# A change to a kernel

A Trainium2 kernel in raw Bass. Each change is traced through the code before it is run; then its result is given, and at the end why.

## The inputs

From the reference program:

~~~python
kernel_name = 'mk_xattn_ffn_d2_seqx_r8_6bc5bf'
~~~

The reference program's inputs, by name, type and shape:

~~~text
x: float32 [16, 56, 128]
ctx_1024: float32 [16, 1500, 128]
L0_xattn_W_v: float32 [128, 128]
L0_xattn_W_k: float32 [128, 128]
L0_xattn_W_q: float32 [128, 128]
L0_xattn_W_o: float32 [128, 128]
L0_xattn_b_o: float32 [128]
L0_ffn_router_w: float32 [128, 8]
L0_ffn_router_b: float32 [8]
L0_ffn_routed_w1: float32 [8, 128, 64]
L0_ffn_routed_w3: float32 [8, 128, 64]
L0_ffn_routed_w2: float32 [8, 64, 128]
L0_ffn_shared_w1: float32 [2, 128, 64]
L0_ffn_shared_w3: float32 [2, 128, 64]
L0_ffn_shared_w2: float32 [2, 64, 128]
L1_xattn_ln_m_g: float32 [128]
L1_xattn_ln_m_b: float32 [128]
L1_xattn_ln_l_g: float32 [128]
L1_xattn_ln_l_b: float32 [128]
L1_xattn_Wq: float32 [128, 1024]
L1_xattn_Wkv: float32 [128, 2048]
L1_xattn_Wout: float32 [1024, 128]
L1_ffn_gate_w: float32 [8, 128]
L1_ffn_expert_bias: float32 [8]
L1_ffn_w_up: float32 [8, 512, 128]
L1_ffn_w_down: float32 [8, 128, 512]
~~~

## The kernel

This version passes the check below. Parts that the changes do not touch are left out, as marked.

~~~python
from contextlib import ExitStack
import concourse.bass as bass
from concourse import mybir
F32 = mybir.dt.float32
F32R = mybir.dt.float32r
BF16 = mybir.dt.bfloat16
U32 = mybir.dt.uint32
ALU = mybir.AluOpType
ACT = mybir.ActivationFunctionType
AX = mybir.AxisListType
B, NQ, D = 16, 56, 128
NCTX = 1500
KT, KP = 12, 125
HEADS = 16
NTOK = B * NQ
TT = NTOK // 128
HALF = NTOK // 2
HQ = HEADS * NQ
PAIR = 2 * NQ
NJ = HEADS // 2
CH = 500
NC = NCTX // CH
HD0, HD1 = 8, 64
GQ = 4 * NQ
VW = 4 * HD0 + 1
VPARTS = 2 * 4 * HD0 + 1
VPAD = 66
MT = HQ // 128
E0, HID0 = 8, 64
E1, I1 = 8, 512
LN_EPS = 1e-5
GATE_EPS = 1e-6
LAG = 2
PB = LAG + 1
SPLIT = (1, 3)
CONSTS = 128 + 4 + 2 + 8 + HEADS + VW
def at_least(eng, sem, count):
    if isinstance(count, int) and count <= 0:
        return
    eng.wait_ge(sem, count)
class Chain:
    def __init__(self, eng, sem):
        self.eng, self.sem, self.n, self.offset = eng, sem, 0, 0
    def link(self, ins):
        self.n += 1
        ins.then_inc(self.sem, 1)
        self.eng.wait_ge(self.sem, self.offset + self.n)
class Ring:
    def __init__(self, banks, names, full, free):
        self.banks, self.full, self.free = banks, full, free
        self.place = {name: k for k, name in enumerate(names)}
        n = len(banks)
        self.uses = [len(range(k, len(names), n)) for k in range(n)]
    def __call__(self, name, rounds=0):
        k = self.place[name]
        slot = k % len(self.banks)
        return self.banks[slot], self.full[slot], self.free[slot], rounds * self.uses[slot] + k // len(self.banks)
class StepRing:
    def __init__(self, banks, names, fin, second, full, free):
        self.banks, self.full, self.free = banks, full, free
        self.names, self.ends, self.second = names, fin, second
    def counts(self, name):
        k, bank = self.names.index(name), name in self.second
        same = [n for n in self.names if (n in self.second) == bank]
        before = [n for n in self.names[:k] if (n in self.second) == bank]
        return [sum(1 for n in group if (n in self.ends) == ends) for group in (same, before) for ends in (False, True)]
    def place(self, name, before):
        k = int(name in self.second)
        return self.banks[k], self.full[k], self.free[k], before
    def prep(self, name, b):
        P, F, p, f = self.counts(name)
        ends = 0 if isinstance(b, int) and b < 2 else F * (b - 2) + f
        return self.place(name, P * b + p + ends)
    def fin(self, name, b):
        P, F, p, f = self.counts(name)
        prepared = P * B if isinstance(b, int) and b > B - 3 else P * (b + 2) + p
        return self.place(name, prepared + F * b + f)
def woven(heavy, light, n):
    out = []
    for k, h in enumerate(heavy):
        out += [h] + light[n * k:n * k + n]
    return out + light[n * len(heavy):]
def batch_loop(eng, chain, step):
    step(0, 0)
    before = chain.n
    step(1, 1)
    start, stride = chain.n, 2 * (chain.n - before)
    with eng.Fori(1, B // 2 - 1) as i:
        chain.n, chain.offset = start, (i - 1) * stride
        step(2 * i, 0)
        step(2 * i + 1, 1)
    chain.n, chain.offset = start + (B // 2 - 2) * stride, 0
    step(B - 2, 0)
    step(B - 1, 1)
def spread(groups, pieces, weight):
    out, total, n = [], sum(weight(p) for p in pieces), len(groups)
    done, k = 0, 0
    for p in pieces:
        done += weight(p)
        while k < n and (k + 1) * total <= done * n:
            out += groups[k]
            k += 1
        out.append(p)
    return out + sum(groups[k:], [])
def weight(piece):
    kind, name = piece
    if name == ("row", 0):
        return 2
    return {"k": 1.5, "T": 1.5, "q": 1.5}.get(name[0], 1)
def build(nc, A, out):
    x_tok = A["x"].rearrange("b q d -> (b q) d").rearrange("(t p) d -> p t d", p=128)
    out_tok = out.rearrange("b q d -> (b q) d").rearrange("(t p) d -> p t d", p=128)
    ctx_rows = A["ctx_1024"].rearrange("b (p t) d -> b p t d", p=KP)
    with ExitStack() as outer:
        def tensor(stack, name, shape, dt=F32):
            return stack.enter_context(nc.sbuf_tensor(name, shape, dt))
        def sem(name):
            return outer.enter_context(nc.semaphore(name))
        def sems(name, n):
            return [sem(f"{name}{i}") for i in range(n)]
        ps = outer.enter_context(nc.psum_tensor("ps", [128, 8, 512], F32))
        cst = tensor(outer, "cst", [128, CONSTS])
        ident = cst[:, 0:128]
        group_mask = cst[:, 128:132]
        pair_mask = cst[:, 132:134]
        iota8 = cst[:, 134:142]
        head_mask = cst[:, 142:142 + HEADS]
        fold = cst[:, 142 + HEADS:CONSTS]
        ident_bf = tensor(outer, "ident_bf", [128, 128], BF16)
        x_nat = tensor(outer, "x_nat", [128, TT, D])
        h_nat = tensor(outer, "h_nat", [128, TT, D])
        hT = tensor(outer, "hT", [128, NTOK])
        stats = tensor(outer, "stats", [128, TT, 6])
        mv = tensor(outer, "mv", [128, TT, 2])
        rstd = tensor(outer, "rstd", [128, TT])
# ... lines 136 to 163 left out
def row_tiles(k):
    return range(0, 3) if k == 0 else range(2 * k + 1, 2 * k + 3)
def split_tiles(t):
    return sum(1 for i in range(t) if i % 4 in SPLIT)
def row_columns(k):
    return slice(128 * row_tiles(k).start, 128 * row_tiles(k).stop)
def transposed_tiles(h):
    return range(0, 4) if h == 0 else range(4, TT)
def phase_queries(nc, A, sem, sems, ps, T):
    cst, ident, ident_bf, x_nat, h_nat, hT, q_parts = (
        T[k] for k in "cst ident ident_bf x_nat h_nat hT q_parts".split())
# ... lines 175 to 178 left out
    wq3 = T["l0"].enter_context(nc.sbuf_tensor("wq3", [128, 4, 3, 32], F32))
    with nc.Block() as block:
        @block.sync
        def _(sp):
            sp.dma_start(cst[:], A["consts"]).then_inc(const_in, 16)
            sp.dma_start(x_nat[:], T["x_tok"]).then_inc(x_in, 16)
            sp.dma_start(T["wq0"][:], A["L0_xattn_W_q"]).then_inc(w0_in, 16)
            sp.dma_start(T["wk0"][:], A["L0_xattn_W_k"]).then_inc(w0_in, 16)
            sp.dma_start(T["wv0"][:], A["L0_xattn_W_v"]).then_inc(w0_in, 16)
# ... lines 188 to 209 left out
        def _(act):
            act.wait_ge(var_ready, 1)
            nc.scalar.activation(T["rstd"][:], T["rstd"][:], ACT.Sqrt).then_inc(root_done, 1)
            for k in range(8):
                g, h = k // 2, k % 2
                act.wait_ge(q_full, k + 3)
                nc.scalar.activation(q_parts[:, g, HALF * h:HALF * (h + 1)], ps[0:96, (2 + k) % 8, 0:HALF],
                                     ACT.Copy).then_inc(q_hi_ready, 1)
            for h in range(2):
                act.wait_ge(q_full, h + 11)
                nc.scalar.activation(T["qT"][:, HALF * h:HALF * (h + 1)], ps[:, 2 + h, 0:HALF], ACT.Copy)
# ... lines 221 to 238 left out
def phase_attention0(nc, A, sem, sems, ps, T, ctx_rows):
    ident, ident_bf, q_parts, AT0, ctx_mv = (T[k] for k in "ident ident_bf q_parts AT0 ctx_mv".split())
    SCALE = 1.0 / float(D) ** 0.5
    STACK = 12 * 16
    with ExitStack() as st:
        def sb(name, shape, dt=F32):
            return st.enter_context(nc.sbuf_tensor(name, shape, dt))
        ctx = [sb(f"a_ctx{s}", [KP, KT, D]) for s in range(2)]
        ctxT = sb("a_ctxT", [128, NCTX])
        k_hi = sb("a_k_hi", [128, NCTX], F32R)
        k_lo = sb("a_k_lo", [128, NCTX], F32R)
        k_bf = sb("a_k_bf", [128, NCTX], BF16)
        k_parts = [sb(f"a_k_parts{s}", [97, 4, NCTX], F32R) for s in range(2)]
        vals = [[sb(f"a_vals{s}{c}", [KP, KT // 4, 4, VPAD], F32R if c in SPLIT else F32) for c in range(4)]
                for s in range(2)]
        q_rows = [sb(f"a_q_rows{s}", [97, 4, 4, NQ], F32R) for s in range(2)]
        q_bf = sb("a_q_bf", [128, HQ], BF16)
        qT = T["qT"]
        mx = sb("a_mx", [128, MT, NC])
        negm = sb("a_negm", [128, MT], BF16)
        P = [sb(f"a_P{k}", [KP, 4, GQ]) for k in range(PB)]
        P_hi = [sb(f"a_P_hi{k}", [KP, 4, GQ], F32R) for k in range(PB)]
        P_lo = [sb(f"a_P_lo{k}", [KP, 4, GQ], F32R) for k in range(PB)]
        c_st = sb("a_c_st", [KP, KT, 6])
        c_mv = sb("a_c_mv", [KP, KT, 2])
        rden = sb("a_rden", [PAIR, NJ])
        o_T = sb("a_o_T", [VPARTS, HQ])
        o_sel = sb("a_o_sel", [PAIR, 4, 2, HD0])
        o_nat = sb("a_o_nat", [PAIR, 2 * NJ, HD0])
        ctx_in, k_stacked = sems("a_ctx_in", 2), sems("a_k_stacked", 2)
        ctx_measured = sem("a_ctx_measured")
        sp_turn = sem("a_sp_turn")
        aux_full, aux_free = sems("a_aux_full", 2), sems("a_aux_free", 2)
        k_bf_ready, q_ready, negm_ready, const_ready = (sem("a_" + n) for n in
                                                        "k_bf_ready q_ready negm_ready const_ready".split())
        s_full, exp_done = sems("a_s_full", 2), sems("a_exp_done", 2)
        lo_ready, v_hi_ready, pv_done, o_ready, o_free = (sem("a_" + n) for n in "lo_ready v_hi_ready pv_done o_ready o_free".split())
        own_v = sem("a_own_v")
        fin = [("o_nat",), ("oT",)]
        maxima = [("max", c, j) for c in range(NC) for j in range(MT)]
        rows = [("row", k) for k in range(3)]
        aux_names = [("o_nat",), ("ctxT", 0), ("k", 0), ("ctxT", 1), ("oT",)] \
            + woven([("k", 1), ("ctxT", 2), ("k", 2)] + [("v", c) for c in range(4)], maxima, 3) + rows
        names = [n for n in aux_names if n not in fin]
        aux = StepRing([6, 7], aux_names, fin, maxima + [("ctxT", 0), ("ctxT", 1), ("row", 1)], aux_full, aux_free)
        ring = aux.prep
        def order(b):
            first, last = isinstance(b, int) and b == 0, isinstance(b, int) and b == B - 1
            groups = []
            for t in range(KT):
                groups.append([("scores", t)])
                if t:
                    groups[-1].append(("part", t - 1))
                elif not first:
                    groups[-1].append(("late part", KT - 1))
                if t >= LAG:
                    groups += [[("weigh", (t - LAG, h))] for h in range(2)]
                elif not first:
                    groups += [[("late", (t + KT - LAG, h))] for h in range(2)]
            if not first:
                groups[3 * LAG - 1].append(("copy", None))
            rest = [("fin" if n in fin else "prepare", n) for n in aux_names if not (first if n in fin else last)]
            return sum(groups[:3 * LAG + 1], []) + spread(groups[3 * LAG + 1:-2], rest, weight) + sum(groups[-2:], [])
        with nc.Block() as block:
            @block.sync
            def _(sp):
                def load(b, s):
                    if not (isinstance(b, int) and b < 2):
                        bank, full, free, u = ring(("ctxT", NC - 1), b - 2)
                        sp.wait_ge(free, u + 1)
                        sp.sem_inc(sp_turn, 1)
                        sp.wait_ge(ctx_measured, b - 1)
                    sp.dma_start(ctx[s][:], ctx_rows[b]).then_inc(ctx_in[s], 16)
                def stack(b, s):
                    if not (isinstance(b, int) and b < 2):
                        sp.wait_ge(pv_done, KT * (b - 1))
                        sp.sem_inc(sp_turn, 1)
                    bank, full, free, u = ring(("k", NC - 1), b)
                    sp.wait_ge(free, u + 1)
                    for g in range(4):
                        for r, part in enumerate((k_hi, k_hi, k_lo)):
                            sp.dma_start(k_parts[s][32 * r:32 * r + 32, g, :].bitcast(F32),
                                         part[32 * g:32 * g + 32, :].bitcast(F32)).then_inc(k_stacked[s], 16)
                load(0, 0)
                load(1, 1)
# ... lines 324 to 333 left out
            def _(pool):
                for s in range(2):
                    for c in range(4):
                        if c not in SPLIT:
                            nc.gpsimd.memset(vals[s][c][:, :, :, 4 * HD0:VPARTS - 1], 0.0)
                        ones = vals[s][c][:, :, :, VPARTS - 1:]
                        nc.gpsimd.memset(ones.bitcast(F32) if c in SPLIT else ones, 1.0)
                nc.gpsimd.memset(o_nat[:, NJ:, :], 0.0).then_inc(const_ready, 1)
                def step(b, s):
                    at_least(pool, negm_ready, b)
                    nc.gpsimd.tensor_tensor(
                        q_bf[:].rearrange("p (h q) -> p h q", h=HEADS),
                        T["head_mask"].unsqueeze(2).broadcast_to((128, HEADS, NQ)),
                        qT[:, bass.ds(b * NQ, NQ)].unsqueeze(1).broadcast_to((128, HEADS, NQ)), ALU.mult)
                    at_least(pool, pv_done, KT * (b - 1))
                    for g in range(4):
                        last = nc.gpsimd.tensor_tensor(
                            q_rows[s][0:96, g], T["group_mask"][0:96].unsqueeze(2).broadcast_to((96, 4, NQ)),
                            q_parts[:, g, bass.ds(b * NQ, NQ)].bitcast(F32).unsqueeze(1).broadcast_to((96, 4, NQ)), ALU.mult)
                    last.then_inc(q_ready, 1)
# ... lines 354 to 359 left out
            def _(v):
                chain = Chain(v, own_v)
                def prepare(b, s, name):
                    kind, c = name[0:2]
                    bank, full, free, u = ring(name, b)
                    if kind == "ctxT":
                        if c == 0:
                            v.wait_ge(ctx_in[s], 8 * (b - s) + 16)
# ... lines 368 to 390 left out
                    elif kind == "max":
                        v.wait_ge(full, u + 1)
                        nc.vector.tensor_reduce(mx[:, name[2], c:c + 1], ps[:, bank, 0:CH], AX.X, ALU.max).then_inc(free, 1)
                        if name == ("max", NC - 1, MT - 1):
                            v.wait_ge(free, u + 1)
                            nc.vector.tensor_reduce(negm[:], mx[:], AX.X, ALU.max, negate=True).then_inc(negm_ready, 1)
                    else:
                        v.wait_ge(full, u + 1)
                        cols = row_columns(c)
                        nc.vector.tensor_copy(q_rows[s][96:97].rearrange("p g h q -> p (g h q)")[:, cols],
                                              ps[96:97, bank, 0:cols.stop - cols.start]).then_inc(free, 1)
                def finish(b, s):
                    bank, full, free, u = aux.fin(("o_nat",), b)
                    v.wait_ge(full, u + 1)
                    o = ps[0:PAIR, bank, 0:NJ * VW].rearrange("p (g a w) -> p g a w", g=4, a=2)
                    for a in range(2):
                        nc.vector.tensor_scalar(o_sel[:, :, a, :], o[:, :, a, 16 * a:16 * a + 8],
                                                T["pair_mask"][0:PAIR, 0:1], None, ALU.mult)
                    chain.link(nc.vector.reciprocal(rden[:].rearrange("p (g a) -> p g a", g=4), o[:, :, :, VW - 1]))
                    for a in range(2):
                        last = nc.vector.scalar_tensor_tensor(o_sel[:, :, a, :], o[:, :, a, 16 * a + 8:16 * a + 16],
                                                              T["pair_mask"][0:PAIR, 1:2], o_sel[:, :, a, :], ALU.mult, ALU.add)
                    last.then_inc(free, 1)
                    v.wait_ge(free, u + 1)
                    nc.vector.tensor_tensor(o_nat[:, 0:NJ, :], o_sel[:].rearrange("p g a d -> p (g a) d"),
                                            rden[:].unsqueeze(2).broadcast_to((PAIR, NJ, HD0)), ALU.mult).then_inc(o_ready, 1)
                def part(b, t):
                    if t % 4 not in SPLIT:
                        return
                    v.wait_ge(exp_done[t % 2], KT // 2 * b + t // 2 + 1)
                    nc.vector.tensor_tensor(P_lo[t % PB][:], P[t % PB][:], P_hi[t % PB][:].bitcast(F32),
                                            ALU.subtract).then_inc(lo_ready, 1)
                def step(b, s):
                    for kind, what in order(b):
                        if kind == "part":
                            part(b, what)
                        elif kind == "late part":
                            part(b - 1, what)
                        elif kind == "fin":
                            if what == ("o_nat",):
                                finish(b - 1, 1 - s)
                        elif kind == "prepare":
                            prepare(b + 1, 1 - s, what)
                for s in range(2):
                    nc.vector.memset(k_parts[s][96:97].bitcast(F32), 1.0).then_inc(const_ready, 1)
                for n in names:
                    prepare(0, 0, n)
                batch_loop(v, chain, step)
                part(B - 1, KT - 1)
                finish(B - 1, 1)
            @block.scalar
            def _(act):
                def prepare(b, s, name):
                    kind = name[0]
                    if kind not in ("ctxT", "k", "v"):
                        return
                    c = name[1]
                    bank, full, free, u = ring(name, b)
                    act.wait_ge(full, u + 1)
                    cols = slice(c * CH, (c + 1) * CH)
                    if kind == "ctxT":
                        nc.scalar.activation(ctxT[:, cols], ps[:, bank, 0:CH], ACT.Copy).then_inc(free, 1)
                    elif kind == "k":
                        if c == 0 and not (isinstance(b, int) and b == 0):
                            act.wait_ge(k_stacked[1 - s], STACK // 2 * (b - 2 + s) + STACK)
                        nc.scalar.activation(k_hi[:, cols], ps[:, bank, 0:CH], ACT.Copy)
                        nc.scalar.activation(k_bf[:, cols], ps[:, bank, 0:CH], ACT.Copy).then_inc(k_bf_ready, 1)
                    else:
                        nc.scalar.activation(
                            vals[s][c][:, :, :, 0:4 * HD0],
                            ps[0:KP, bank, 0:384].rearrange("p (t g w) -> p t g w", t=3, g=4),
                            ACT.Copy).then_inc(v_hi_ready if c in SPLIT else free, 1)
                def copy_out(b):
                    act.wait_ge(pv_done, KT * (b + 1))
                    nc.scalar.activation(o_T[:].rearrange("p (h c) -> p h c", h=2), ps[0:VPARTS, 4:6, 0:HALF],
                                         ACT.Copy).then_inc(o_free, 1)
                def finish(b):
                    bank, full, free, u = aux.fin(("oT",), b)
                    act.wait_ge(full, u + 1)
                    nc.scalar.activation(AT0[:, :, bass.ds(b * NQ, NQ)],
                                         ps[0:64, bank, 0:PAIR].rearrange("p (a q) -> p a q", a=2), ACT.Copy).then_inc(free, 1)
                def step(b, s):
                    for kind, what in order(b):
                        if kind == "scores":
                            t = what
                            scores = ps[0:KP, 2 * (t % 2):2 * (t % 2) + 2, 0:HALF]
                            at_least(act, pv_done, KT * b + t + 1 - PB)
                            act.wait_ge(s_full[t % 2], KT // 2 * b + t // 2 + 1)
                            if t % 4 in SPLIT:
                                nc.scalar.activation(P_hi[t % PB][:].rearrange("p (a g) c -> p a (g c)", a=2), scores,
                                                     ACT.Exp, scale=SCALE)
                            nc.scalar.activation(P[t % PB][:].rearrange("p (a g) c -> p a (g c)", a=2), scores,
                                                 ACT.Exp, scale=SCALE).then_inc(exp_done[t % 2], 1)
                        elif kind == "copy":
                            copy_out(b - 1)
                        elif kind == "fin":
                            if what == ("oT",):
                                finish(b - 1)
                        elif kind == "prepare":
                            prepare(b + 1, 1 - s, what)
                for n in names:
                    prepare(0, 0, n)
                batch_loop(act, Chain(act, None), step)
                copy_out(B - 1)
                finish(B - 1)
            @block.tensor
            def _(pe):
                def prepare(b, s, name):
                    kind = name[0]
                    bank, full, free, u = ring(name, b)
                    at_least(pe, free, u)
                    if kind == "ctxT":
                        c = name[1]
                        if c == 0:
# ... lines 505 to 508 left out
                    elif kind == "k":
                        c = name[1]
                        _, _, free_t, ut = ring(("ctxT", c), b)
                        pe.wait_ge(free_t, ut + 1)
                        last = nc.tensor.matmul(ps[:, bank, 0:CH], T["wk0"][:], ctxT[:, c * CH:(c + 1) * CH],
                                                start=True, stop=True)
                    elif kind == "v":
                        c = name[1]
                        for k in range(3):
                            last = nc.tensor.matmul(ps[0:KP, bank, 128 * k:128 * (k + 1)],
                                                    ctxT[:, (c + 4 * k) * KP:(c + 4 * k + 1) * KP], T["wv0"][:],
                                                    start=True, stop=True)
                    elif kind == "max":
# ... lines 522 to 525 left out
                        last = nc.tensor.matmul(ps[:, bank, 0:CH], q_bf[:, 128 * j:128 * (j + 1)],
                                                k_bf[:, c * CH:(c + 1) * CH], start=True, stop=True)
                    else:
                        if name[1] == 0:
                            pe.wait_ge(negm_ready, b + 1)
# ... lines 531 to 534 left out
                def finish(b, name):
                    bank, full, free, u = aux.fin(name, b)
                    pe.wait_ge(free, u)
                    if name == ("o_nat",):
                        pe.wait_ge(o_free, b + 1)
                        for j in range(NJ):
                            last = nc.tensor.matmul(ps[0:PAIR, bank, VW * j:VW * (j + 1)], o_T[:, PAIR * j:PAIR * (j + 1)],
                                                    T["fold"][0:VPARTS], start=True, stop=True)
                    else:
                        pe.wait_ge(o_ready, b + 1)
                        last = nc.tensor.transpose(ps[:, bank, 0:PAIR], o_nat[:].rearrange("p j d -> p (j d)"),
                                                   ident[0:PAIR, 0:PAIR])
                    last.then_inc(full, 1)
                def weigh(b, s, t, h):
                    if t == 0 and h == 0:
                        at_least(pe, o_free, b)
                    split = t % 4 in SPLIT
                    if h == 0 and split:
                        pe.wait_ge(lo_ready, KT // 4 * len(SPLIT) * b + split_tiles(t) + 1)
                    elif h == 0:
                        pe.wait_ge(exp_done[t % 2], KT // 2 * b + t // 2 + 1)
                    for a in range(2):
                        g = 2 * h + a
                        for n, probs in enumerate((P_hi, P_lo) if split else (P,)):
                            last = nc.tensor.matmul(ps[0:VPAD, 4 + h, GQ * a:GQ * (a + 1)], vals[s][t % 4][:, t // 4, g, :],
                                                    probs[t % PB][:, g, :], start=(t == 0 and a == 0 and n == 0),
# ... lines 561 to 563 left out
                def step(b, s):
                    for kind, what in order(b):
                        if kind == "scores":
                            t = what
                            if t == 0:
                                _, _, free, ur = ring(("row", 2), b)
                                pe.wait_ge(free, ur + 1)
                                pe.wait_ge(k_stacked[s], STACK // 2 * (b - s) + STACK)
                            at_least(pe, exp_done[t % 2], KT // 2 * b + t // 2)
                            for g in range(4):
                                last = nc.tensor.matmul(ps[0:KP, 2 * (t % 2) + g // 2, (g % 2) * GQ:(g % 2 + 1) * GQ],
                                                        k_parts[s][:, g, KP * t:KP * (t + 1)],
                                                        q_rows[s][:, g].rearrange("p h q -> p (h q)"), start=True, stop=True)
                            last.then_inc(s_full[t % 2], 1)
                        elif kind == "weigh":
                            weigh(b, s, *what)
                        elif kind == "late":
                            weigh(b - 1, 1 - s, *what)
                        elif kind == "fin":
                            finish(b - 1, what)
                        elif kind == "prepare":
                            prepare(b + 1, 1 - s, what)
# ... lines 586 to 594 left out
def phase_ffn0(nc, A, sem, sems, ps, T):
    ident, x_nat, h_nat, hT, AT0 = (T[k] for k in "ident x_nat h_nat hT AT0".split())
    EP = E0 // 2 + 1
    with ExitStack() as st:
        def sb(name, shape, dt=F32):
            return st.enter_context(nc.sbuf_tensor(name, shape, dt))
# ... lines 601 to 608 left out
        H = sb("f_H", [128, EP, NTOK])
# ... lines 610 to 713 left out
                def claim(name):
                    bank, fu, fr, u = ring(name)
                    at_least(pe, fr, u)
                    return bank, fu
# ... lines 718 to 758 left out
def phase_attention1(nc, A, sem, sems, ps, T, ctx_rows):
    ident, ident_bf, x_nat, h_nat, ctx_mv, AT1 = (T[k] for k in "ident ident_bf x_nat h_nat ctx_mv AT1".split())
    SCALE = float(HD1) ** -0.5
    INNER = HEADS * HD1
    NT = KT + 1
    with ExitStack() as st:
        def sb(name, shape, dt=F32, stack=st):
            return stack.enter_context(nc.sbuf_tensor(name, shape, dt))
# ... lines 767 to 771 left out
        with ExitStack() as pre:
# ... lines 773 to 775 left out
            M = [sb(f"b_M{i}", [128, 128], stack=pre) for i in range(2)]
# ... lines 777 to 785 left out
                def _(sp):
                    for k, n in enumerate(("ln_m_g", "ln_m_b", "ln_l_g", "ln_l_b")):
                        sp.dma_start(gb[:, k:k + 1], A["L1_xattn_" + n].rearrange("(p a) -> p a", a=1)).then_inc(gb_in, 16)
                    sp.dma_start(wkv_raw[:], A["L1_xattn_Wkv"]).then_inc(w_in, 16)
                    sp.dma_start(wq_raw[:], A["L1_xattn_Wq"]).then_inc(w_in, 16)
# ... lines 791 to 885 left out
        P = sb("b_P", [KP, 2, HALF])
# ... lines 887 to 889 left out
        U = [sb(f"b_U{i}", [128, HEADS, NQ]) for i in range(2)]
        rden = sb("b_rden", [NQ, HEADS])
        o_nat = sb("b_o_nat", [NQ, HEADS, HD1])
# ... lines 893 to 898 left out
        fin = [("Ul", h) for h in range(2)] + [("out", k) for k in range(4)] + [("oT", h) for h in range(2)]
        maxima = [("max", c, j) for c in range(NC) for j in range(MT)]
        rows = [("row", k) for k in range(3)]
        aux_names = [("Ul", 0), ("Ul", 1), ("l_nat",), ("q",), ("T", 0), ("Q", 0, 0), ("Q", 0, 1)] \
            + woven([("out", 0), ("T", 1), ("out", 1), ("out", 2), ("T", 2), ("out", 3), ("oT", 0), ("Q", 1, 0), ("oT", 1),
                     ("Q", 1, 1)], maxima, 2) + [("max_l",)] + rows
        prep = [n for n in aux_names if n not in fin]
        ring = StepRing([6, 7], aux_names, fin, maxima + [("Ul", 1), ("q",), ("Q", 0, 0), ("max_l",), ("row", 1)],
                        aux_full, aux_free)
        aux_prep, aux_fin = ring.prep, ring.fin
        def order(b):
            first, last = isinstance(b, int) and b == 0, isinstance(b, int) and b == B - 1
            groups = []
            for t in range(NT):
                groups.append([("scores", t)])
                if t:
                    groups[-1].append(("part", t - 1))
                if t >= LAG:
                    groups += [[("weigh", (t - LAG, h))] for h in range(2)]
                elif t + NT - LAG < KT and not first:
                    groups += [[("late", (t + NT - LAG, h))] for h in range(2)]
                if t == LAG - 2 and not first:
                    groups.append([("copy", None)] + [("fin", n) for n in fin if n[0] == "Ul"])
            rest = [("fin" if n in fin else "prepare", n) for n in aux_names[2:] if not (first if n in fin else last)]
            return sum(groups[:5], []) + spread(groups[5:-5], rest, weight) + sum(groups[-5:], [])
        def s_use(b, t):
            return t % 2, b * (NT // 2 + 1 if t % 2 == 0 else NT // 2) + t // 2
        with nc.Block() as block:
            @block.sync
            def _(sp):
                sp.dma_start(ctx[:], ctx_rows[0]).then_inc(ctx_in, 16)
                with sp.Fori(1, B) as b:
                    sp.wait_ge(y_ready, b)
                    sp.dma_start(ctx[:], ctx_rows[b]).then_inc(ctx_in, 16)
            @block.gpsimd
            def _(pool):
                def step(b, s):
                    if not (isinstance(b, int) and b == 0):
                        pool.wait_ge(hi_ready, NC * b)
                        pool.sem_inc(pool_turn, 1)
                    nc.gpsimd.tensor_copy(c_mv[:, :, 0], ctx_mv[:, bass.ds(b * KT, KT), 0])
                    nc.gpsimd.tensor_copy(c_mv[:, :, 1], ctx_r[:, bass.ds(b * KT, KT)]).then_inc(own_p, 1)
                    pool.wait_ge(own_p, 3 * b + 1)
                    pool.sem_inc(pool_turn, 1)
                    pool.wait_ge(ctx_in, 16 * b + 16)
                    pool.sem_inc(pool_turn, 1)
                    if not (isinstance(b, int) and b == 0):
                        pool.wait_ge(parts_ready, b)
                        pool.sem_inc(pool_turn, 1)
                    for t in range(KT):
                        last = nc.gpsimd.tensor_scalar(y[:, t, :], ctx[:, t, :], c_mv[:, t, 0:1], c_mv[:, t, 1:2],
                                                       ALU.subtract, ALU.mult)
                    last.then_inc(own_p, 1)
                    pool.wait_ge(own_p, 3 * b + 2)
                    pool.sem_inc(pool_turn, 1)
                    nc.gpsimd.memset(y[:, :, 0:1], 1.0).then_inc(y_ready, 1)
                    pool.wait_ge(y_ready, b + 1)
                    pool.sem_inc(pool_turn, 1)
                    if not (isinstance(b, int) and b < 2):
                        pool.wait_ge(pv_done, KT * (b - 1))
                        pool.sem_inc(pool_turn, 1)
                    nc.gpsimd.tensor_copy(y_hi[s][:], y[:]).then_inc(own_p, 1)
                    pool.wait_ge(own_p, 3 * b + 3)
                    pool.sem_inc(pool_turn, 1)
                    nc.gpsimd.tensor_tensor(y_lo[s][:], y[:], y_hi[s][:].bitcast(F32), ALU.subtract).then_inc(parts_ready, 1)
# ... lines 964 to 969 left out
            def _(v):
                chain = Chain(v, own_v)
                def prepare(b, s, name):
                    kind = name[0]
                    bank, fu, fr, u = aux_prep(name, b)
# ... lines 975 to 1004 left out
                    elif kind == "max_l":
# ... lines 1006 to 1008 left out
                        v.wait_ge(fr, u + 1)
                        nc.vector.tensor_reduce(negm[:], mx[:].rearrange("p c j -> p j c"), AX.X, ALU.max,
                                                negate=True).then_inc(mx_ready, 1)
                    else:
                        v.wait_ge(fu, u + 1)
                        cols = row_columns(name[1])
                        for i in range(2):
                            row = Q_f[i][0:1, cols]
                            last = nc.vector.tensor_tensor(row, row, ps[0:1, bank, 0:cols.stop - cols.start], ALU.add)
                        last.then_inc(fr, 1)
                        v.wait_ge(fr, u + 1)
                        for i in range(2):
                            last = nc.vector.tensor_copy(Q_hi[s][i][:, cols], Q_f[i][:, cols])
                        chain.link(last)
                        for i in range(2):
                            last = nc.vector.tensor_tensor(Q_lo[s][i][:, cols], Q_f[i][:, cols],
                                                           Q_hi[s][i][:, cols].bitcast(F32), ALU.subtract)
                        last.then_inc(Q_ready, 1)
                def finish(b, name):
                    kind, k = name
                    if kind != "out":
                        return
                    bank, fu, fr, u = aux_fin(name, b)
                    v.wait_ge(fu, u + 1)
                    o = ps[0:NQ, bank, 0:4 * (HD1 + 1)].rearrange("p (h w) -> p h w", h=4)
                    chain.link(nc.vector.reciprocal(rden[:, 4 * k:4 * k + 4], o[:, :, HD1]))
                    nc.vector.tensor_tensor(o_nat[:, 4 * k:4 * k + 4, :], o[:, :, 0:HD1],
                                            rden[:, 4 * k:4 * k + 4].unsqueeze(2).broadcast_to((NQ, 4, HD1)),
                                            ALU.mult).then_inc(fr, 1)
                def step(b, s):
                    for kind, what in order(b):
                        if kind == "part":
                            k, u = s_use(b, what)
                            v.wait_ge(exp_done[k], u + 1)
                            nc.vector.tensor_tensor(P_lo[what % PB][:], P[:], P_hi[what % PB][:].bitcast(F32),
                                                    ALU.subtract).then_inc(lo_ready, 1)
                        elif kind == "fin":
                            finish(b - 1, what)
                        elif kind == "prepare":
                            prepare(b + 1, 1 - s, what)
                for buf in l_hi + l_lo:
                    nc.vector.memset(buf[:, NQ:].bitcast(F32), 0.0)
                for buf in l_nat + [P_l]:
                    nc.vector.memset(buf[:], 0.0)
                last = nc.vector.memset(q_bd, 0.0)
                chain.link(last)
                v.sem_inc(zero_ready, 1)
                for n in prep:
                    prepare(0, 0, n)
                batch_loop(v, chain, step)
                for n in fin:
                    finish(B - 1, n)
            @block.scalar
            def _(act):
                def prepare(b, s, name):
                    kind = name[0]
                    if kind not in ("T", "l_nat"):
                        return
                    bank, fu, fr, u = aux_prep(name, b)
                    act.wait_ge(fu, u + 1)
                    if kind == "T":
# ... lines 1070 to 1074 left out
                        nc.scalar.activation(yT_bf[:, cols], ps[:, bank, 0:CH], ACT.Copy).then_inc(hi_ready, 1)
                    else:
                        nc.scalar.activation(l_nat[s][0:NQ], ps[0:NQ, bank, 0:D], ACT.Copy).then_inc(fr, 1)
                def copy_out(b):
                    act.wait_ge(pv_done, KT * (b + 1))
                    nc.scalar.activation(U[0][:].rearrange("p (a h) q -> p a (h q)", a=2), ps[:, 4:6, 0:HALF],
                                         ACT.Copy).then_inc(u_free, 1)
                def finish(b, name):
                    kind, k = name
                    if kind == "out":
                        return
                    bank, fu, fr, u = aux_fin(name, b)
                    act.wait_ge(fu, u + 1)
                    if kind == "Ul":
                        nc.scalar.activation(U[1][:, 8 * k:8 * k + 8, :].rearrange("p h q -> p (h q)"), ps[:, bank, 0:HALF],
                                             ACT.Copy).then_inc(fr, 1)
                    else:
                        nc.scalar.activation(AT1[:, 4 * k:4 * k + 4, bass.ds(b * NQ, NQ)],
                                             ps[:, bank, 0:4 * NQ].rearrange("p (j q) -> p j q", j=4), ACT.Copy).then_inc(fr, 1)
                def step(b, s):
                    for kind, what in order(b):
                        if kind == "scores":
                            t = what
                            k, u = s_use(b, t)
                            act.wait_ge(s_full[k], u + 1)
                            if t == KT:
                                nc.scalar.activation(P_l[0:NQ], ps[0:NQ, 2 * k:2 * k + 2, 0:HALF], ACT.Exp,
                                                     scale=SCALE).then_inc(exp_done[k], 1)
                                continue
                            at_least(act, pv_done, KT * b + t + 1 - PB)
                            nc.scalar.activation(P_hi[t % PB][:], ps[0:KP, 2 * k:2 * k + 2, 0:HALF], ACT.Exp, scale=SCALE)
                            at_least(act, lo_ready, KT * b + t)
                            nc.scalar.activation(P[:], ps[0:KP, 2 * k:2 * k + 2, 0:HALF], ACT.Exp,
                                                 scale=SCALE).then_inc(exp_done[k], 1)
                        elif kind == "copy":
                            copy_out(b - 1)
                        elif kind == "fin":
                            finish(b - 1, what)
                        elif kind == "prepare":
                            prepare(b + 1, 1 - s, what)
                act.wait_ge(zero_ready, 1)
                for n in prep:
                    prepare(0, 0, n)
                batch_loop(act, Chain(act, None), step)
                copy_out(B - 1)
                for n in fin:
                    finish(B - 1, n)
            @block.tensor
            def _(pe):
                def prepare(b, s, name):
                    kind = name[0]
                    bank, fu, fr, u = aux_prep(name, b)
# ... lines 1127 to 1155 left out
                    elif kind == "max_l":
                        pe.wait_ge(Q_bf_ready, 2 * b + 2)
                        for j in range(MT):
                            last = nc.tensor.matmul(ps[:, bank, NQ * j:NQ * (j + 1)], Q_bf[1][:, 128 * j:128 * (j + 1)],
                                                    l_bf[:], start=True, stop=True)
                    else:
                        if name[1] == 0:
                            pe.wait_ge(mx_ready, b + 1)
# ... lines 1164 to 1195 left out
                def weigh(b, s, t, h):
                    if t == 0 and h == 0:
                        at_least(pe, u_free, b)
                        pe.wait_ge(parts_ready, b + 1)
                    if h == 0:
                        pe.wait_ge(lo_ready, KT * b + t + 1)
                    o = ps[:, 4 + h, 0:HALF]
                    nc.tensor.matmul(o, y_hi[s][:, t, :], P_hi[t % PB][:, h, :], start=(t == 0), stop=False)
                    nc.tensor.matmul(o, y_hi[s][:, t, :], P_lo[t % PB][:, h, :], start=False, stop=False)
                    last = nc.tensor.matmul(o, y_lo[s][:, t, :], P_hi[t % PB][:, h, :], start=False, stop=(t == KT - 1))
                    if h:
                        last.then_inc(pv_done, 1)
                def step(b, s):
                    for kind, what in order(b):
                        if kind == "scores":
                            t = what
                            k, u = s_use(b, t)
                            if t == 0:
                                pe.wait_ge(Q_ready, 3 * (b + 1))
                            at_least(pe, exp_done[k], u)
                            i = int(t == KT)
                            if i:
                                hi, lo, rows = l_hi[s][:], l_lo[s][:], 128
                            else:
                                hi, lo, rows = yT_hi[s][:, KP * t:KP * (t + 1)], yT_lo[s][:, KP * t:KP * (t + 1)], KP
                            for h in range(2):
                                o = ps[0:rows, 2 * k + h, 0:HALF]
                                cols = slice(HALF * h, HALF * (h + 1))
                                nc.tensor.matmul(o, hi, Q_hi[s][i][:, cols], start=True, stop=False)
                                nc.tensor.matmul(o, hi, Q_lo[s][i][:, cols], start=False, stop=False)
                                last = nc.tensor.matmul(o, lo, Q_hi[s][i][:, cols], start=False, stop=True)
                            last.then_inc(s_full[k], 1)
                        elif kind == "weigh":
                            weigh(b, s, *what)
                        elif kind == "late":
                            weigh(b - 1, 1 - s, *what)
                        elif kind == "fin":
                            finish(b - 1, 1 - s, what)
                        elif kind == "prepare":
                            prepare(b + 1, 1 - s, what)
# ... lines 1236 to 1256 left out
def phase_ffn1(nc, A, sem, sems, ps, T, out_tok):
    ident, x_nat, h_nat, hT, AT1 = (T[k] for k in "ident x_nat h_nat hT AT1".split())
    KI = I1 // 128
    with ExitStack() as st:
        def sb(name, shape, dt=F32):
            return st.enter_context(nc.sbuf_tensor(name, shape, dt))
# ... lines 1263 to 1270 left out
        H = [sb(f"g_H{k}", [128, KI, NTOK]) for k in range(2)]
# ... lines 1272 to 1292 left out
            def _(sp):
                sp.dma_start(gw[:], A["L1_ffn_gate_w"]).then_inc(small_in, 16)
                sp.dma_start(eb[:], A["L1_ffn_expert_bias"].rearrange("(a n) -> a n", a=1).broadcast_to((128, E1))).then_inc(small_in, 16)
                sp.dma_start(wout[:], A["L1_xattn_Wout"].rearrange("(j p) n -> p j n", p=128)).then_inc(small_in, 16)
                sp.dma_start(up[:], A["L1_ffn_w_up"].rearrange("e (k p) d -> p e k d", p=128)).then_inc(w_in, 16)
                sp.dma_start(down[:], A["L1_ffn_w_down"].rearrange("e p i -> p e i")).then_inc(w_in, 16)
                sp.wait_ge(result_ready, 1)
                sp.dma_start(out_tok, acc[:]).then_inc(out_done, 16)
                sp.wait_ge(out_done, 16)
# ... lines 1302 to 1304 left out
                def take(name):
                    bank, fu, fr, u = ring(name)
                    v.wait_ge(fu, u + 1)
                    return bank, fr, u
# ... lines 1309 to 1329 left out
                def divide(a, s):
                    chain.link(nc.vector.reciprocal(s, s))
                    chain.link(nc.vector.tensor_tensor(a, a, s.unsqueeze(2).broadcast_to((128, TT, E1)), ALU.mult))
# ... lines 1333 to 1338 left out
                def weights(e):
                    bank, fr, u = take(("upT", e))
                    nc.vector.tensor_copy(upT[e % 2][:], ps[:, bank, :]).then_inc(fr, 1)
                    bank, fr, u = take(("downT", e))
                    nc.vector.tensor_copy(downT[e % 2][:], ps[:, bank, :]).then_inc(fr, 1)
# ... lines 1344 to 1379 left out
                def claim(name):
                    bank, fu, fr, u = ring(name)
                    at_least(pe, fr, u)
                    return bank, fu
                def copied(name):
                    bank, fu, fr, u = ring(name)
                    pe.wait_ge(fr, u + 1)
# ... lines 1387 to 1409 left out
                def outputs(e):
                    for k in range(KI):
                        for h in range(2):
                            copied(("h", e, k, h))
                    for h in range(2):
                        bank, fu = claim(("y", e, h))
                        for n, t in enumerate(transposed_tiles(h)):
                            for k in range(KI):
                                last = nc.tensor.matmul(ps[:, bank, D * n:D * (n + 1)], H[e % 2][:, k, 128 * t:128 * (t + 1)],
                                                        downT[e % 2][:, 128 * k:128 * (k + 1)],
                                                        start=(k == 0), stop=(k == KI - 1))
                        last.then_inc(fu, 1)
# ... lines 1422 to 1440 left out
_INS = ["x", "ctx_1024", "L0_xattn_W_v", "L0_xattn_W_k", "L0_xattn_W_q", "L0_xattn_W_o", "L0_xattn_b_o",
# ... lines 1442 to 1455 left out
    for part in range(2):
# ... lines 1457 to 1459 left out
def kernel(**inputs):
# ... lines 1461 to 1465 left out
    for name, a in [(n, inputs[n]) for n in _INS] + [("consts", constants())]:
        a = np.ascontiguousarray(a)
        arrays[f"in_{name}_dram"] = a
        aps[name] = nc.dram_tensor(f"in_{name}_dram", a.shape, mybir.dt.from_np(a.dtype), kind="ExternalInput").ap()
    out = nc.dram_tensor("out_0_dram", (B, NQ, D), F32, kind="ExternalOutput").ap()
# ... lines 1471 to 1474 left out
~~~

## The check

Each version is built for the chip and then run in the instruction-level simulator with its race detector on. The run must end, and the outputs must be finite and agree with the reference within bounds. A version can fail by a data race, a semaphore race, a deadlock, NaN or inf, wrong values, a read of memory that it has not written, or a refusal by the build. The simulator fills memory that was never written with NaN and refuses most reads of bytes that still belong to an earlier tile. The race detector takes semaphore waits and drains, with what follows from them, as order. Queue order serves between TensorE's matmuls and transposes, except in the row-tile case below; on another engine it does not order a compute instruction's write after an earlier compute instruction's read, whatever the distance. It also counts as data races, when nothing orders them, two engines on one PSUM bank and 32-partition quadrant, reads included; two matmuls from different row tiles of one tiling mode into one bank and quadrant; and two Pool instructions in which different Q7 cores both read or both write the same 16 partitions, the cores being counted from each operand's start partition. A wait on an engine's compute instruction covers its earlier compute instructions. Most reads of SBUF or PSUM bytes last written under another tensor's name are refused, padding included.

## Change 1, to the kernel above

~~~diff
--- before.py
+++ after.py
@@ -102,6 +102,19 @@
             k += 1
         out.append(p)
     return out + sum(groups[k:], [])
+def delayed(items, slow, by):
+    out, held, left = [], [], 0
+    for item in items:
+        if slow(item):
+            out += held
+            held, left = [item], by
+        else:
+            out.append(item)
+            left -= 1
+            if left <= 0:
+                out += held
+                held = []
+    return out + held
 def weight(piece):
     kind, name = piece
     if name == ("row", 0):
@@ -277,7 +290,7 @@
         fin = [("o_nat",), ("oT",)]
         maxima = [("max", c, j) for c in range(NC) for j in range(MT)]
         rows = [("row", k) for k in range(3)]
-        aux_names = [("o_nat",), ("ctxT", 0), ("k", 0), ("ctxT", 1), ("oT",)] \
+        aux_names = [("ctxT", 0), ("o_nat",), ("ctxT", 1), ("k", 0), ("oT",)] \
             + woven([("k", 1), ("ctxT", 2), ("k", 2)] + [("v", c) for c in range(4)], maxima, 3) + rows
         names = [n for n in aux_names if n not in fin]
         aux = StepRing([6, 7], aux_names, fin, maxima + [("ctxT", 0), ("ctxT", 1), ("row", 1)], aux_full, aux_free)
@@ -421,7 +434,8 @@
                     nc.vector.tensor_tensor(P_lo[t % PB][:], P[t % PB][:], P_hi[t % PB][:].bitcast(F32),
                                             ALU.subtract).then_inc(lo_ready, 1)
                 def step(b, s):
-                    for kind, what in order(b):
+                    items = [i for i in order(b) if i[0] in ("part", "late part", "prepare") or i == ("fin", ("o_nat",))]
+                    for kind, what in delayed(items, lambda i: i[0] == "prepare" and i[1][0] in ("k", "v"), 2):
                         if kind == "part":
                             part(b, what)
                         elif kind == "late part":
@@ -1036,7 +1050,8 @@
                                             rden[:, 4 * k:4 * k + 4].unsqueeze(2).broadcast_to((NQ, 4, HD1)),
                                             ALU.mult).then_inc(fr, 1)
                 def step(b, s):
-                    for kind, what in order(b):
+                    items = [i for i in order(b) if i[0] in ("part", "prepare") or i[0] == "fin" and i[1][0] == "out"]
+                    for kind, what in delayed(items, lambda i: i[0] == "prepare" and i[1][0] == "T", 2):
                         if kind == "part":
                             k, u = s_use(b, what)
                             v.wait_ge(exp_done[k], u + 1)
~~~

### Trace

1. The diff, hunk by hunk.
 - Adds `delayed(items, slow, by)`, a build-time reordering of a list.
 - Attention 0, `aux_names`: the start becomes ctxT0, o_nat, ctxT1, k0, oT (banks 6 and 7, `aux_full`, `aux_free`).
 - Attention 0, vector `step`: filters its items and delays "k" and "v" pieces by 2 items.
 - Attention 1, vector `step`: filters its items and delays "T" pieces by 2 items.
 - No tensor, shape or operand is added.

2. `delayed` by hand. A slow item flushes what is held, becomes held, and sets `left` to 2. Each other item is emitted first, `left` drops, and at 0 the held piece follows. A held piece is therefore emitted after the second following item, or at the next slow item. Filtering drops items that the vector branches ignored anyway; `finish` in attention 1 returns for non-"out" names.

3. Do the counts of `StepRing` still match after the new `aux_names`? Bank 7 keeps ctxT0, ctxT1, maxima, row1. Bank 6 keeps o_nat, k0, oT, k1, ctxT2, k2, v0..v3, row0, row2. The order within each bank is unchanged, so P, F, p and f are unchanged. All engines use the same list. PE's k0 waits `free_t` at `ut + 1` for ctxT0, which ACT raises before ctxT1; a higher value also satisfies it. The o_nat piece needs `o_free`, and "copy" stands in groups[5], inside the undelayed head. The counts close.

4. Attention 0, a middle step: can a held piece block something the vector needs first? Weights total 38.5 and the spread has 27 groups (7..33), with scores t at index 3t-7.
 - ctxT0 (done 1), weigh, o_nat (2), weigh, ctxT1 (3), scores 3 and part 2, k0 (4.5), oT (5.5: 148.5 < 154, no group), weigh, k1 (7).
 - PE's oT waits for k0's `free`. On the vector, the next kept item after k0 is k1, which flushes k0. No part lies between.
 - k1, then max0 (8), scores 4 with part 3, max1 (9). k1 is released after part 3, whose scores 3 went out earlier. ctxT2, the next bank 6 user, comes after max2, so it is not needed before the release.
 - k2: max6, part 5, release; scores 5 was earlier.
 - v0..v3 each have three maxima before the next bank 6 user; maxima use bank 7. v3: max18, max19, release, then row0 later.
 The release always precedes the next bank 6 wait.

5. Attention 0, edges. In step 0 the fins are absent, the total is 36.5 and there are 23 groups. k0 (3.5) is followed by one weigh and k1 (5), so it is flushed at once. k1 is released after max1, and ctxT2 comes after max2. In the last step no prepare exists. The prologue `for n in names` is not delayed. `Chain` numbers links as emitted, with the same number per step, so its stride holds. This part closes.

6. Does delaying k expose k_lo or k_hi? SP's `stack` waits `free` of k2 at `u + 1`, and ACT's next k0 waits `k_stacked`. Those waits follow the pieces wherever they are emitted, so the reuse remains ordered.

7. Attention 1: which bank does T0 use, and who follows? Second-bank names are maxima, ("Ul",1), ("q",), ("Q",0,0), max_l and ("row",1). So T0 is in bank 6, Q00 in bank 7, Q01 in bank 6 again, directly after T0 there.

8. Who frees T0's bank? On ACT, the T branch ends with `nc.scalar.activation(yT_bf[:, cols], ps[:, bank, 0:CH], ACT.Copy).then_inc(hi_ready, 1)`. That still reads the bank and raises `hi_ready`, not `fr`; l_nat is the ACT piece that raises `fr`. The vector's T body (in the part-omitted `prepare`) is the remaining reader, and `yT_lo` is used by PE. The release of bank 6 after T0 thus falls to the vector. PE's opening wait in this `prepare` is also omitted; the printed attention-0 form is `at_least(pe, free, u)`, and `StepRing` returns u for that purpose. Without such a wait, Q01 would overwrite the bank under its readers.

9. Step 0 of attention 1. Total weight is 37 without fins. Groups number 35, spread groups 5..29 are 25, scores 3 at index 0.
 - l_nat (1: 25 < 37), q (2.5: index 0, scores 3 and part 2), T0 (4: 100 ≥ 74, weigh), Q00 (5: 125 ≥ 111, weigh), Q01 (6: 150 ≥ 148, index 3, scores 4 and part 3, before Q01).
 - Vector: T0 held, Q00, part 3, T0 released, Q01. Part 3 needs exp of tile 3, whose scores preceded T0 on PE. This step escapes.

10. Step 1, the first with fins. Weights: l_nat 1, q 1.5, T 4.5, Q 4, out 4, oT 2, maxima 21, max_l 1, rows 4: 43. Groups: t=0 gives scores, two late weighs and the copy group (4); t=1 gives one; t=2..12 give 33; in all 38. The spread covers 5..32, that is 28, with scores 2 at index 0 and scores 3 at index 3.
 - l_nat: 28 < 43, no group.
 - q, done 2.5: 70 ≥ 43, index 0 (scores 2, part 1).
 - T0, done 4: 112 ≥ 86, index 1 (weigh).
 - Q00, done 5: 140 ≥ 129, index 2 (weigh).
 - Q01, done 6: 168 < 172, no group.
 - out0, done 7: 196 ≥ 172, index 3 (scores 3, part 2).
 The vector's kept items are T0, Q00, Q01 in a row, no part between.

11. What does the vector then issue? T0 is held with left 2; Q00 is emitted, left 1; Q01 is emitted, left 0; then T0. The ACT guard admits only "T" and "l_nat", so consuming Q01 from PSUM falls to the vector, which must wait for Q01's full count. PE cannot issue Q01 until T0's `fr` arrives in bank 6. That increment is behind Q01 in the vector's own stream. The vector waits for PE, and PE waits for the vector.

12. Could another increment let PE past? Bank 6 uses are serial, and u counts all earlier ones, T0 included. The last before T0 is l_nat, so the count stays one short. The Trainium skill's debugging page names unsatisfiable semaphore waits as a cause of hangs, and this is one.

13. Weighing: attention 0 holds up, since k0 is flushed by k1 and later holds end before the next bank 6 use. In attention 1, step 1 makes a circular wait on every schedule, because it rests on program order alone. The omitted bodies of T and Q leave a small doubt, but ACT's printed increments point one way. The forecast is a hang in the second step of attention 1.

Verdict before the run: it deadlocks (chance of passing: 4 in 100).

### Result

The version deadlocked.

~~~text
DeadlockException: Deadlock detected!
simulate(): machine quiescent with 45 timeline(s) still parked — deadlock:
  core 0 I-10734: parked on SemWait { wait: SyncWait { sync_type: semaphore, id: 198, ant_name: Some("b_y_ready"), wait_mode: sem_ge_reg, wait_value: None, wait_reg: Some("SP_SP___fori_4620_i_snap_4623") }, receive_overhead_ns: 0 }
  core 0 I-4766: parked on SemWait { wait: SyncWait { sync_type: semaphore, id: 200, ant_name: Some("b_hi_ready"), wait_mode: sem_ge_reg, wait_value: None, wait_reg: Some("Pool_tmp_4763") }, receive_overhead_ns: 8 }
  core 0 I-5077: parked on SemWait { wait: SyncWait { sync_type: semaphore, id: 187, ant_name: Some("b_aux_full0"), wait_mode: sem_ge_imm, wait_value: Some(22), wait_reg: None }, receive_overhead_ns: 7 }
[cut]
~~~

## Trying a fix

Steps 10 to 12 hold. `b_aux_full0` at 22 belongs to the vector's Q01 of batch 2: two rounds of 9 preparing uses, then ("Ul", 0), l_nat and T0 make 21 earlier uses. T0 must be released before Q01; only Q00 stands between them.

~~~diff
--- before.py
+++ after.py
@@ -1052,5 +1052,5 @@
                 def step(b, s):
                     items = [i for i in order(b) if i[0] in ("part", "prepare") or i[0] == "fin" and i[1][0] == "out"]
-                    for kind, what in delayed(items, lambda i: i[0] == "prepare" and i[1][0] == "T", 2):
+                    for kind, what in delayed(items, lambda i: i[0] == "prepare" and i[1][0] == "T", 1):
                         if kind == "part":
                             k, u = s_use(b, what)
~~~

With a delay of one, T0 follows Q00 or a part, and so always precedes Q01. T1 and T2 each have two maxima in bank 7 before the next bank 6 piece, so both are released in time. Parts crossed by a held piece need scores issued before it. Counts and chain links per step are unchanged. The left-out T and Q bodies could still hide a race that relied on their old order; step 0 already ran Q00 before T0, which makes that unlikely. Chance of passing: 88 in 100.

The patched version passed the check.

The pass confirms that freeing T0 ahead of Q01 closes the cycle in attention 1; the patched version was not run on a chip. It cures the fault and adds no wait. It gives up one item of delay for every T piece, though T1 and T2 had two maxima before the next bank 6 piece and could have kept 2. No run tested the `aux_names` reordering or the attention 0 delay alone.

## Why change 1 failed

The deciding rule comes from the code: a stream parked on a wait cannot reach its own later release, so a held piece must be emitted before the same stream waits for its bank's next user, or for anything that the engine blocked on that bank issues after it. Before change 1 the vector took T0 in list order, ahead of Q01, which protected these lines. A chip would likely hang too, since these are in-order semaphore waits; not run.

The trace in hindsight. The forecast was right, and for the right cause. Step 10 decided it: with total 43 and 28 spread groups, Q01 gives 168 < 172, so no part falls between Q00 and Q01. Steps 11 and 12 hold as well. Steps 8 and 11 rested on the left-out bodies of T and Q and on PE's left-out opening wait; the value 22 on `b_aux_full0`, and the pass of the patched version, which changes only this delay, bear that reading out. Step 9's escape in step 0 also fits, because the wait for 22 belongs to step 1.

To carry over. When a change delays pieces in one engine's stream, list for each held piece the next user of its bank and check that no delay, in any unrolled or looped step, carries its release past that engine's wait on that user or on anything queued behind it.
